# A change to a kernel

A Trainium2 kernel in raw Bass. Each change is traced through the code before it is run; then its result is given, and at the end why.

## The inputs

From the reference program:

~~~python
kernel_name = 'mk_decoder_preln_d1_seqx_r8_3d35d0'
~~~

The reference program's inputs, by name, type and shape:

~~~text
x: float32 [64, 128, 128]
ctx_1024: float32 [64, 120, 128]
mask_Bx1xS2x1_bk0: bool [64, 1, 120, 1]
L0_attn_W_DQ: float32 [128, 32]
L0_attn_W_UQ: float32 [32, 128]
L0_attn_W_QR: float32 [32, 64]
L0_attn_W_DKV: float32 [128, 32]
L0_attn_W_UK: float32 [32, 128]
L0_attn_W_UV: float32 [32, 128]
L0_attn_W_KR: float32 [128, 4]
L0_attn_W_O: float32 [128, 128]
L0_xattn_q1W: float32 [128, 128]
L0_xattn_w1W: float32 [128, 128]
L0_xattn_o1W: float32 [128, 128]
L0_xattn_q2W: float32 [128, 128]
L0_xattn_w2W: float32 [128, 128]
L0_xattn_o2W: float32 [128, 128]
L0_xattn_ffW1: float32 [128, 512]
L0_xattn_ffb1: float32 [512]
L0_xattn_ffW2: float32 [512, 128]
L0_xattn_ffb2: float32 [128]
L0_xattn_g1: float32 [128]
L0_xattn_b1: float32 [128]
L0_xattn_g2: float32 [128]
L0_xattn_b2: float32 [128]
L0_xattn_g3: float32 [128]
L0_xattn_b3: float32 [128]
L0_ffn_router_w: float32 [16, 128]
L0_ffn_router_b: float32 [16]
L0_ffn_expert_w: float32 [16, 128, 128]
~~~

## The kernel

This version passes the check below. Parts that the changes do not touch are left out, as marked.

~~~python
import math
from contextlib import ExitStack
import numpy as np
import concourse.bass as bass
from concourse import mybir
F32 = mybir.dt.float32
F16 = mybir.dt.float16
BF16 = mybir.dt.bfloat16
U8 = mybir.dt.uint8
ALU = mybir.AluOpType
ACT = mybir.ActivationFunctionType
AX = mybir.AxisListType.X
B, S, D = 64, 128, 128
SC = 120
H, DH, DR, DL = 16, 8, 4, 32
FF = 4 * D
E, TOPK = 16, 6
NJ, NG = 4, H // 4
QW = 4
NQ = B // QW
# ... lines 21 to 27 stand in the diff
MQ, MK, MV, MR = 0, H * DH, 2 * H * DH, 3 * H * DH
MEND = MR + H * DR + DR
ROWS_MLA = 2 * (DH + DR)
MLA, SA, CA = 0, 1, 2
LEAD = 16
class Signal:
    def __init__(self, sem, base=0):
        self.sem, self.base = sem, LEAD + base
    def at(self, n):
        return self.base + n
def apart(eng):
    eng.nop(nofuse=True)
def decoder_kernel(nc, a, out):
    ctx = ExitStack()
    with ctx:
        def sb(name, shape, dt=F32):
            return ctx.enter_context(nc.sbuf_tensor(name, shape, dt))
# ... lines 45 to 48 left out
        X = sb("X", [128, B, D])
        Y = sb("Y", [128, B, D])
        T = sb("T", [128, B, 128])
        L = sb("L", [128, B, E])
        id32 = sb("id32", [128, 128])
        id16 = sb("id16", [128, 128], F16)
        idb = sb("idb", [128, 128], BF16)
        cosT = sb("cosT", [128, DR])
        nsin = sb("nsin", [128, DR // 2])
        psin = sb("psin", [128, DR // 2])
# ... lines 59 to 65 stand in the diff
        w_uq = sb("w_uq", [DL, H * DH + H * DR])
        w_ukv = sb("w_ukv", [DL, 2 * H * DH])
        w_mla = sb("w_mla", [128, MEND])
        w_raw = sb("w_raw", [128, 4, D])
        w_x1 = sb("w_x1", [128, 2, D])
        w_x2 = sb("w_x2", [128, 2, D])
        w_o = sb("w_o", [128, 3, D])
# ... lines 73 to 76 left out
        gb = sb("gb", [128, 6, D])
# ... lines 78 to 88 left out
        st6 = sb("st6", [128, 2, 6])
        mv = sb("mv", [128, 2, 2])
        veps = sb("veps", [128, 2])
        rstd = sb("rstd", [128, 2])
        xn = sb("xn", [128, 2, D])
        cx = sb("cx", [SC, 2, D])
        xnT = sb("xnT", [128, 2, 256])
# ... lines 96 to 99 left out
        QK = sb("QK", [128, 2, 3, H, 32], F16)
        QKT = sb("QKT", [128, 2, 3, NG, 128], F16)
        V = sb("V", [128, 2, H, 32])
        negm = sb("negm", [128, 2, NJ, 32], BF16)
        mT = sb("mT", [128, 2, 128], BF16)
        nmr = sb("nmr", [128, 2, SC], BF16)
        P = sb("P", [128, 2, NJ, NG, 128])
        OT = sb("OT", [128, 2, NG * 128])
        rden = sb("rden", [128, 2, H])
        O = sb("O", [128, 2, D])
        OTT = sb("OTT", [128, 2, 128])
        st6c = sb("st6c", [128, 2, 6])
        mvc = sb("mvc", [128, 2, 2])
        vepsc = sb("vepsc", [128, 2])
        rstdc = sb("rstdc", [128, 2])
        r0 = sb("r0", [128, 2, D])
        r1 = sb("r1", [128, 2, D])
        r2 = sb("r2", [128, 2, D])
        SS = ps("SS", [128, NJ, NG, 128])
        B0 = ps("B0", [128, 512])
        B1 = ps("B1", [128, 2, NG, 128], F16)
        B2 = ps("B2", [128, 512])
# ... lines 122 to 127 stand in the diff
        s_init, s_small = sem("init_done"), sem("small_transposed")
        s_wt, s_wtc, s_wf, s_wfc = (sem(n) for n in
                                    ("wd_transposed", "wd_copied", "wf_product", "wf_copied"))
        s_mr, s_prep2, s_prep = sem("mask_terms"), sem("later_weights_ready"), sem("weights_ready")
        per_batch = {
# ... lines 133 to 139 stand in the diff
            "took": (1, 1, 1), "statsc": (0, 1, 1), "aggrc": (0, 1, 1), "vepsc": (0, 1, 1),
            "rstdc": (0, 1, 1), "nrm": (0, 1, 1), "gain": (0, 1, 1), "done": (0, 1, 1)}
        attn_sem = {n: sem(f"attn_{n}") for n in per_batch}
        sems = [{n: Signal(attn_sem[n], B * sum(c[:k])) for n, c in per_batch.items()} for k in range(3)]
        s_ctx = [sem("ctx_loaded0"), sem("ctx_loaded1")]
        NW2 = 4 + 2 + 4 + 6 + 3
        block = ctx.enter_context(nc.Block())
        def pe_step(pe, p, norm, proj, soft, vals, outp):
            q = 1 - p
# ... lines 149 to 154 stand in the diff
                for u in range(2):
                    for g in range(NG):
                        for j in (2 * u, 2 * u + 1):
                            if k == MLA:
                                r = slice(32 * j, 32 * j + ROWS_MLA)
                                pe.matmul(SS[:, j, g, :], QKT[r, p, 1, g, :], QKT[r, p, 0, g, :],
                                          start=True, stop=False)
                                mm = pe.matmul(SS[:, j, g, :], QKT[r, p, 2, g, :], QKT[r, p, 0, g, :],
                                               start=False, stop=True)
                            else:
                                r = slice(32 * j, 32 * j + 32)
                                pe.matmul(SS[0:nk, j, g, :], sel[32 * j:32 * j + NG, g, 0:nk],
                                          mT[32 * j:32 * j + NG, p, :], start=True, stop=False)
# ... lines 168 to 197 stand in the diff
                pe.transpose(B3[:, 0:128], xn[:, q, :], id32[:]).then_inc(m["xnT_ps"].sem, 1)
# ... lines 199 to 221 stand in the diff
                pe.wait_ge(m["xnT"].sem, m["xnT"].at(s + 2))
                pe.wait_ge(m["lo"].sem, m["lo"].at(s + 1))
                if k == MLA:
                    pe.matmul(B0[:, 0:MEND], xnT[:, q, 0:128], w_mla[:], start=True, stop=True
                              ).then_inc(m["proj"].sem, 1)
                elif k == SA:
                    pe.matmul(B0[:, 0:256], xnT[:, q, 0:128], w_x1[:].rearrange("p a n -> p (a n)"),
                              start=True, stop=True).then_inc(m["proj"].sem, 1)
                else:
# ... lines 231 to 251 stand in the diff
                pe.wait_ge(m["lo"].sem, m["lo"].at(s + 2))
                if outp:
                    pe.wait_ge(sems[outp[0]]["took"].sem, sems[outp[0]]["took"].at(outp[1] - 1))
                for t in range(2):
                    n = 128 if t == 0 else nk
                    for g in range(NG):
                        mm = pe.transpose(B1[:, t, g, 0:n],
                                          QK[0:n, q, t, 4 * g:4 * g + 4, :].rearrange("t h r -> t (h r)"),
                                          id16[0:n, 0:n])
                mm.then_inc(m["qkT_ps"].sem, 1)
# ... lines 262 to 282 stand in the diff
                m, nk = sems[k], SC if k == CA else S
                act.wait_ge(m["ST"].sem, m["ST"].at(2 * s + u + 1))
                act.wait_ge(m["PV"].sem, m["PV"].at(s - 1))
                o = P[0:nk, p, 2 * u:2 * u + 2].rearrange("k j g q -> k (j g q)")
                src = SS[0:nk, 2 * u:2 * u + 2].rearrange("k j g q -> k (j g q)")
                if k == CA:
                    apart(act)
                    act.activation(o, src, ACT.Exp, bias=maskbias[:, bass.ds(s, 1)], scale=SCALE_X
                                   ).then_inc(m["exp"].sem, 1)
# ... lines 292 to 319 stand in the diff
                                   B0[:, 0:MV].rearrange("t (a h d) -> t a h d", a=2, d=DH),
                                   ACT.Copy).then_inc(m["hi"].sem, 1)
                    act.activation(V[:, q, :, 0:DH], B0[:, MV:MR].rearrange("t (h d) -> t h d", d=DH),
                                   ACT.Copy).then_inc(m["v"].sem, 1)
                else:
                    qv = B0[:, 0:128].rearrange("t (h o d) -> t h o d", o=1, d=DH).broadcast_to([128, H, 2, DH])
                    act.activation(QK[:, q, 0, :, 0:2 * DH].rearrange("t h (r d) -> t h r d", r=2), qv,
                                   ACT.Copy).then_inc(m["hi"].sem, 1)
                    if k == CA:
                        act.wait_ge(m["lo"].sem, m["lo"].at(s))
# ... lines 330 to 332 left out
                    act.activation(V[0:nk, q, :, 0:DH], B0[0:nk, 128:256].rearrange("t (h d) -> t h d", d=DH),
                                   ACT.Copy).then_inc(m["v"].sem, 1)
                    if k == CA:
                        act.wait_ge(m["kf"].sem, m["kf"].at(s + 2))
                        src = kf[0:nk, q, :]
                    else:
                        src = B0[0:nk, 128:256]
# ... lines 340 to 354 stand in the diff
                m = sems[MLA]
                v.wait_ge(m["exp"].sem, m["exp"].at(2 * s + u + 1))
                for j in (2 * u, 2 * u + 1):
                    ins = v.scalar_tensor_tensor(P[:, p, j], P[:, p, j], P_LO,
# ... lines 359 to 364 stand in the diff
                for u in range(2):
                    v.wait_ge(m["S"].sem, m["S"].at(2 * s + u + 1))
                    v.wait_ge(m["mT_ps"].sem, m["mT_ps"].at(s - 1))
                    v.tensor_reduce(negm[:, p, 2 * u:2 * u + 2, 0:NG], SS[:, 2 * u:2 * u + 2, :, 0:nk],
                                    AX, ALU.max, negate=True).then_inc(m["max"].sem, 1)
            if outp:
                k, s = outp
                m, i = sems[k], s - 2
                v.wait_ge(m["wo"].sem, m["wo"].at(s - 1))
                if k == MLA:
                    v.tensor_tensor(X[:, i, :], B1f[:, 0:128], X[:, i, :], ALU.add).then_inc(m["took"].sem, 1)
                else:
                    v.wait_ge(m["nrm"].sem, m["nrm"].at(s - 3))
# ... lines 378 to 422 stand in the diff
                v.wait_ge(m["hi"].sem, m["hi"].at((1 if k == MLA else 2) * (s + 2)))
                v.wait_ge(m["v"].sem, m["v"].at(s + 2))
                if k == MLA:
                    x = B0[:, MR:MEND].rearrange("t (h d) -> t h d", d=DR)
                    x2 = B0[:, MR:MEND].rearrange("t (h c e) -> t h c e", e=2, c=DR // 2)
                    y2 = rt2[:, q].rearrange("t h (c e) -> t h c e", e=2)
                    n = [128, H + 1, DR // 2]
# ... lines 430 to 432 left out
                    v.tensor_tensor(y2[:, :, :, 1], x2[:, :, :, 0], psin[:].unsqueeze(1).broadcast_to(n),
                                    ALU.mult).then_inc(m["t1"].sem, 1)
# ... lines 435 to 438 left out
                    v.wait_ge(m["lo"].sem, m["lo"].at(s))
                    v.tensor_tensor(rr[:, q], rt1[:, q], rt2[:, q], ALU.add).then_inc(m["rot"].sem, 1)
# ... lines 441 to 444 left out
                    v.tensor_copy(QK[:, q, 1, :, DH:DH + DR], kr).then_inc(m["rhi"].sem, 1)
# ... lines 446 to 448 left out
                    v.tensor_tensor(QK[:, q, 1, :, 2 * DH + DR:ROWS_MLA], kr, QK[:, q, 1, :, DH:DH + DR],
                                    ALU.subtract).then_inc(m["lo"].sem, 1)
                else:
                    ksrc = kf[0:nk, q, :] if k == CA else B0[0:nk, 128:256]
                    bc = lambda z, n: z.rearrange("t (h o d) -> t h o d", o=1, d=DH).broadcast_to([n, H, 2, DH])
                    v.tensor_tensor(QK[:, q, 0, :, 2 * DH:32].rearrange("t h (r d) -> t h r d", r=2),
                                    bc(B0[:, 0:128], 128),
                                    QK[:, q, 0, :, 0:2 * DH].rearrange("t h (r d) -> t h r d", r=2),
                                    ALU.subtract)
# ... lines 458 to 510 stand in the diff
                v.wait_ge(m["rstd"].sem, m["rstd"].at(s + 3))
                v.wait_ge(m["xnT_ps"].sem, m["xnT_ps"].at(s + 1))
                if k == SA:
# ... lines 514 to 524 stand in the diff
                k, s = norm
                m = sems[k]
                if isinstance(s, int):
                    po.wait_ge(sems[SA]["done"].sem, sems[SA]["done"].at(s + 3))
# ... lines 529 to 543 stand in the diff
                po.wait_ge(m["aggrc"].sem, m["aggrc"].at(s - 1))
                po.wait_ge(m["rstdc"].sem, m["rstdc"].at(s - 3))
                apart(po)
                po.tensor_scalar(vepsc[:, p:p + 1], mvc[:, p, 1:2], LN_EPS, None, ALU.add
                                 ).then_inc(m["vepsc"].sem, 1)
                po.wait_ge(m["vepsc"].sem, m["vepsc"].at(s - 1))
                po.wait_ge(m["nrm"].sem, m["nrm"].at(s - 3))
                po.tensor_tensor(rstdc[:, p:p + 1], vepsc[:, p:p + 1], neghalf[:, 1:2], ALU.pow
                                 ).then_inc(m["rstdc"].sem, 1)
            if norm and norm[0] != CA:
                k, s = norm
                m = sems[k]
                po.wait_ge(m["aggr"].sem, m["aggr"].at(s + 3))
                po.wait_ge(m["rstd"].sem, m["rstd"].at(s + 1))
                apart(po)
                po.tensor_scalar(veps[:, p:p + 1], mv[:, p, 1:2], LN_EPS, None, ALU.add).then_inc(m["veps"].sem, 1)
                po.wait_ge(m["veps"].sem, m["veps"].at(s + 3))
                po.wait_ge(m["xn"].sem, m["xn"].at(s + 1))
                po.tensor_tensor(rstd[:, p:p + 1], veps[:, p:p + 1], neghalf[:, 1:2], ALU.pow
                                 ).then_inc(m["rstd"].sem, 1)
            if norm and norm[0] == SA:
                k, s = norm
                m = sems[k]
                po.wait_ge(m["xn"].sem, m["xn"].at(s + 3))
                apart(po)
                po.tensor_copy(Y[:, s + 2, :], xn[:, p, :]).then_inc(m["nm"].sem, 1)
            if norm and norm[0] == CA:
                k, s = norm
                m = sems[k]
                po.wait_ge(m["S"].sem, m["S"].at(2 * (s + 1)))
                apart(po)
                po.tensor_copy(nmr[:, p, :], mask_terms[:, s + 2, :]).then_inc(m["nm"].sem, 1)
# ... lines 576 to 601 left out
        NHC = FF // 128
# ... lines 603 to 616 left out
        def mlp_pool_step(po, s, p, runs):
            q = 1 - p
            if runs(1):
                po.wait_ge(f["yT_ps"].sem, f["yT_ps"].at(s))
                po.tensor_copy(yb[:, q], Y[:, bass.ds(QW * (s + 1), QW), :]).then_inc(f["y"].sem, 1)
            if runs(-1):
                for ag, ve, rs in (("ag", "ve", "rs"), ("ag2", "ve2", "rs2")):
                    po.wait_ge(f[ag].sem, f[ag].at(s))
                    apart(po)
                    po.tensor_scalar(ve4[:], mv8[:, :, 1], LN_EPS, None, ALU.add).then_inc(f[ve].sem, 1)
# ... lines 627 to 629 left out
        def mlp_pe_step(pe, s, p, runs):
            q = 1 - p
            if runs(1):
# ... lines 633 to 635 left out
                for b in range(QW):
                    mm = pe.transpose(B0[:, b * 128:(b + 1) * 128], yb[:, q, b, :], id32[:])
                mm.then_inc(f["yT_ps"].sem, 1)
            if runs(-1):
                pe.wait_ge(f["o"].sem, f["o"].at(s))
                pe.wait_ge(f["r"].sem, f["r"].at(s - 1))
                for b in range(QW):
                    mm = pe.transpose(B3[:, b * 128:(b + 1) * 128], oT[:, q, b * 128:(b + 1) * 128], id32[:])
                mm.then_inc(f["b_ps"].sem, 1)
# ... lines 645 to 650 left out
            if runs(-2):
                pe.wait_ge(f["n2"].sem, f["n2"].at(s - 1))
                pe.wait_ge(f["t"].sem, f["t"].at(s - 2))
                for b in range(QW):
                    mm = pe.transpose(B1f[:, b * 128:(b + 1) * 128], t2[:, b, :], id32[:])
                mm.then_inc(f["t_ps"].sem, 1)
            if runs(0):
                pe.wait_ge(f["o"].sem, f["o"].at(s))
                for c in range(NHC):
                    pe.wait_ge(f["h"].sem, f["h"].at(NHC * s + c + 1))
                    mm = pe.matmul(B2[:], w_f2[:, c, :], hT[:, p, c, :], start=(c == 0), stop=(c == NHC - 1))
                mm.then_inc(f["o_ps"].sem, 1)
            if runs(-2):
# ... lines 664 to 668 left out
                for b in range(QW):
                    mm = pe.matmul(B0[:, b * E:(b + 1) * E], tT[:, p, b * 128:(b + 1) * 128], w_r[:],
                                   start=True, stop=True)
                mm.then_inc(f["l_ps"].sem, 1)
# ... lines 673 to 768 left out
        def moe_gates(v, s, p):
# ... lines 770 to 794 left out
            v.tensor_scalar(g6[:, :, 1], g6[:, :, 0], MOE_EPS, None, ALU.add).then_inc(e["s6e"].sem, 1)
            v.wait_ge(e["s6e"].sem, e["s6e"].at(s + 1))
            v.reciprocal(g6[:, :, 2], g6[:, :, 1]).then_inc(e["r6"].sem, 1)
            v.wait_ge(e["r6"].sem, e["r6"].at(s + 1))
            v.tensor_tensor(gsel[:], graw[:], bc(g6[:, :, 2]), ALU.mult).then_inc(e["g1"].sem, 1)
            v.wait_ge(e["g1"].sem, e["g1"].at(s + 1))
            v.tensor_reduce(g6[:, :, 3], gsel[:], AX, ALU.add).then_inc(e["ga"].sem, 1)
# ... lines 802 to 805 left out
            v.reciprocal(g6[:, :, 1], g6[:, :, 0]).then_inc(e["gr"].sem, 1)
            v.wait_ge(e["gr"].sem, e["gr"].at(s + 1))
            v.wait_ge(e["sc"].sem, e["sc"].at(QW * (s - 1)))
            v.tensor_tensor(gate[:, p], gsel[:], bc(g6[:, :, 1]), ALU.mult).then_inc(e["gate"].sem, 1)
# ... lines 810 to 842 left out
        def moe_pool_step(po, s, p, runs):
# ... lines 844 to 848 left out
            if runs(0):
                for b in range(QW):
# ... lines 851 to 853 left out
                    po.tensor_tensor(padd[:, b2], sc[:, b2, 0:4], sc[:, b2, 4:8], ALU.add).then_inc(e["p1"].sem, 1)
# ... lines 855 to 859 left out
                    po.tensor_tensor(psum3[:, b2], padd[:, b2, 0], padd[:, b2, 1], ALU.add).then_inc(e["p3"].sem, 1)
        def moe_dve_step(v, s, p, runs):
            if runs(1):
                moe_logits(v, s + 1)
            if runs(0):
                v.wait_ge(e["gate"].sem, e["gate"].at(s + 1))
                for b in range(QW):
# ... lines 867 to 869 left out
                    for x in range(ND):
                        src = bank(b2, x // 4)[:, x % 4 * D:(x % 4 + 1) * D]
# ... lines 872 to 883 left out
                    v.scalar_tensor_tensor(ob[:, b2, :], acc[:, b2, (ND - 1) % 2, :], epsT[:, p, b:b + 1],
                                           psum3[:, b2], ALU.add, ALU.add).then_inc(e["out"].sem, 1)
            elif runs(1):
                moe_gates(v, s + 1, 1 - p)
        def moe_store(sp):
# ... lines 889 to 893 left out
            for b2 in range(2):
                sp.wait_ge(e_st[b2], 16 * (B // 2))
        @block.vector
        def _(v):
            v.memset(QK[:].rearrange("p a t h r -> p (a t h r)").bitcast(F32), 0.0)
            v.memset(V[:], 0.0).then_inc(s_init, 1)
# ... lines 900 to 906 stand in the diff
            v.tensor_copy(id16[:], id32[:])
            v.tensor_copy(idb[:], id32[:])
            v.tensor_copy(sel[:], sel32[:].unsqueeze(2).broadcast_to([128, NG, 128])).then_inc(s_init, 1)
            v.wait_ge(s_wt, 1)
            v.tensor_copy(w_dT[:, 0, :], B0[0:DL, 0:128])
# ... lines 912 to 915 left out
            v.tensor_copy(w_mla[:, MK:MR], B3[:, 0:256]).then_inc(s_prep, 1)
# ... lines 917 to 932 left out
            for k in (SA, CA):
                seam(v, dve_step, k)
                if k == SA:
                    v.wait_ge(sems[MLA]["took"].sem, sems[MLA]["took"].at(B))
                steady(v, dve_step, k)
            seam(v, dve_step, CA + 1)
            v.wait_ge(sems[CA]["done"].sem, sems[CA]["done"].at(B))
# ... lines 940 to 942 left out
        def warm_up(pe, k):
            pe.wait_ge(sems[k]["lo"].sem, sems[k]["lo"].at(3))
# ... lines 945 to 947 left out
        def _(pe):
# ... lines 949 to 951 left out
            pe.transpose(B0[0:DL, 128:256], w_dqkv[:, DL:2 * DL], id32[:]).then_inc(s_wt, 1)
            pe.wait_ge(s_wtc, 1)
            pe.matmul(B2[:, 0:192], w_dT[:, 0, :], w_uq[:], start=True, stop=True)
            pe.matmul(B3[:, 0:256], w_dT[:, 1, :], w_ukv[:], start=True, stop=True).then_inc(s_wf, 1)
# ... lines 956 to 960 left out
            pe.wait_ge(sems[MLA]["lo"].sem, sems[MLA]["lo"].at(B - 1))
            pe.transpose(B0[0:SC, 320:320 + B], mask_f[:], id32[0:B, 0:B])
            pe.transpose(B0[:, 256:256 + E], w_rt[:], id32[0:E, 0:E]).then_inc(s_small, 1)
# ... lines 964 to 969 left out
            pe.wait_ge(sems[CA]["done"].sem, sems[CA]["done"].at(B))
# ... lines 971 to 974 left out
        def _(act):
# ... lines 976 to 979 left out
            for k in (SA, CA):
                seam(act, act_step, k)
                if k == SA:
                    act.activation(mask_terms[:].rearrange("p b t -> p (b t)"),
                                   mask_rows[:].rearrange("p b t -> p (b t)"),
                                   ACT.Copy, scale=MASKED).then_inc(s_mr, 1)
                steady(act, act_step, k)
            seam(act, act_step, CA + 1)
            act.wait_ge(sems[CA]["done"].sem, sems[CA]["done"].at(B))
# ... lines 989 to 992 left out
        def _(po):
# ... lines 994 to 1004 left out
            po.wait_ge(sems[CA]["done"].sem, sems[CA]["done"].at(B))
# ... lines 1006 to 1084 left out
~~~

## The check

Each version is built for the chip and then run in the instruction-level simulator with its race detector on. The run must end, and the outputs must be finite and agree with the reference within bounds. A version can fail by a data race, a semaphore race, a deadlock, NaN or inf, wrong values, a read of memory that it has not written, or a refusal by the build. The simulator fills memory that was never written with NaN and refuses most reads of bytes that still belong to an earlier tile.

## Change 1, to the kernel above

~~~diff
--- before.py
+++ after.py
@@ -21,7 +21,7 @@
 LN_EPS = 1e-5
 MOE_EPS = 1e-10
 CLIP = 80.0
-MASKED = -1e9
+MASKED = -998244352.0
 SCALE_MLA = 1.0 / math.sqrt(DH + DR)
 SCALE_X = 1.0 / math.sqrt(DH)
 P_LO = math.exp(-CLIP * SCALE_MLA)
@@ -59,7 +59,7 @@
         causal = sb("causal", [128, 128])
         sel32 = sb("sel32", [128, NG])
         sel = sb("sel", [128, NG, 128], BF16)
-        onesb = sb("onesb", [128, 128], BF16)
+        mean = sb("mean", [128, 128], BF16)
         neghalf = sb("neghalf", [128, 4])
         w_dqkv = sb("w_dqkv", [128, 2 * DL])
         w_dT = sb("w_dT", [DL, 2, 128])
@@ -122,6 +122,7 @@
         B3 = ps("B3", [128, 512])
         B1f = B1[:].rearrange("r t g k -> r (t g k)").bitcast(F32)
         B3b = B3[:, 256:320].bitcast(BF16)
+        B3k = B3[:, 128:384].bitcast(F16)
         s_x0, s_x1 = sem("x_first"), sem("x_rest")
         s_c, s_w, s_w2, s_m = (sem(n) for n in
                                ("consts_loaded", "mla_weights_loaded", "weights_loaded", "mask_loaded"))
@@ -133,7 +134,7 @@
             "stats": (1, 1, 0), "aggr": (1, 1, 0), "veps": (1, 1, 0), "rstd": (1, 1, 0), "xn": (1, 1, 1),
             "xnT_ps": (1, 1, 1), "xnT": (1, 1, 1), "proj": (1, 1, 1), "v": (1, 1, 1), "kf": (0, 0, 1),
             "hi": (1, 2, 2), "lo": (1, 1, 1), "t1": (1, 0, 0), "rot": (1, 0, 0), "rhi": (1, 0, 0),
-            "kb": (1, 0, 0), "qkT_ps": (2, 1, 1), "qkT_ps2": (1, 0, 0), "qkT": (1, 1, 1), "nm": (0, 1, 1),
+            "kb": (1, 0, 0), "kbT_ps": (1, 0, 0), "kbT": (1, 0, 0), "qkT_ps": (1, 1, 1), "qkT": (1, 1, 1), "nm": (0, 1, 1),
             "S": (0, 2, 2), "max": (0, 2, 2), "mT_ps": (0, 1, 1), "mT": (0, 1, 1), "ST": (2, 2, 2),
             "exp": (2, 2, 2), "clip": (2, 0, 0), "PV": (1, 1, 1), "OT": (1, 1, 1), "OTt": (1, 1, 1),
             "rden": (1, 1, 1), "O": (1, 1, 1), "O_ps": (1, 1, 1), "OTT": (1, 1, 1), "wo": (1, 1, 1),
@@ -149,6 +150,7 @@
             def score_pass(k, s, m, nk):
                 if k == MLA:
                     pe.wait_ge(m["qkT"].sem, m["qkT"].at(s + 1))
+                    pe.wait_ge(m["kbT"].sem, m["kbT"].at(s + 1))
                     pe.wait_ge(m["exp"].sem, m["exp"].at(2 * s))
                 else:
                     pe.wait_ge(m["mT"].sem, m["mT"].at(s + 1))
@@ -168,30 +170,18 @@
                                 mm = pe.matmul(SS[0:nk, j, g, :], QKT[r, p, 1, g, 0:nk], QKT[r, p, 0, g, :],
                                                start=False, stop=True)
                     mm.then_inc(m["ST"].sem, 1)
-            if soft and soft[0] != MLA:
-                k, s = soft
-                m, nk = sems[k], SC if k == CA else S
-                pe.wait_ge(m["qkT"].sem, m["qkT"].at(s + 1))
-                if k == CA:
-                    pe.wait_ge(m["nm"].sem, m["nm"].at(s + 1))
-                pe.wait_ge(m["exp"].sem, m["exp"].at(2 * s))
-                for u in range(2):
-                    for g in range(NG):
-                        for j in (2 * u, 2 * u + 1):
-                            r = slice(32 * j, 32 * j + 32)
-                            if k == CA:
-                                pe.matmul(SS[:, j, g, 0:nk], onesb[32 * j:32 * j + 1, :],
-                                          nmr[32 * j:32 * j + 1, p, :], start=True, stop=False)
-                            mm = pe.matmul(SS[:, j, g, 0:nk], QKT[r, p, 0, g, :], QKT[r, p, 1, g, 0:nk],
-                                           start=(k != CA), stop=True)
-                    mm.then_inc(m["S"].sem, 1)
-            if soft and soft[0] == MLA:
-                score_pass(*soft, sems[MLA], S)
             if proj:
                 k, s = proj
                 m, nk = sems[k], SC if k == CA else S
                 pe.wait_ge(m["xn"].sem, m["xn"].at(s + 2))
-                pe.wait_ge(m["OTT"].sem, m["OTT"].at(s - 1))
+                pe.wait_ge(m["xnT"].sem, m["xnT"].at(s + 1))
+                if k == MLA:
+                    pe.wait_ge(m["kbT"].sem, m["kbT"].at(s + 1))
+                if k == SA and isinstance(s, int):
+                    pe.wait_ge(sems[MLA]["kbT"].sem, sems[MLA]["kbT"].at(B))
+                if k != MLA:
+                    pe.wait_ge(m["mT"].sem, m["mT"].at(s))
+                pe.wait_ge(m["OTT"].sem, m["OTT"].at(s - 2))
                 if k == CA:
                     pe.wait_ge(s_ctx[q], 8 * (s + 1 - q) + 16)
                     pe.transpose(B3[:, 128:128 + nk], cx[:, q, :], id32[0:nk, 0:nk])
@@ -199,23 +189,35 @@
             if outp:
                 k, s = outp
                 m = sems[k]
-                pe.wait_ge(m["OTT"].sem, m["OTT"].at(s - 1))
-                pe.wait_ge(m["qkT"].sem, m["qkT"].at(s + 1 if proj or soft else B))
-                pe.matmul(B1f[:, 0:128], OTT[:, p, :], w_o[:, k, :], start=True, stop=True
-                          ).then_inc(m["wo"].sem, 1)
-            if vals:
-                k, s = vals
+                pe.wait_ge(m["O"].sem, m["O"].at(s - 1))
+                if not proj:
+                    pe.wait_ge(m["OTT"].sem, m["OTT"].at(s - 2))
+                    pe.wait_ge(m["mT"].sem, m["mT"].at(B if not soft else s))
+                    pe.wait_ge(m["xnT"].sem, m["xnT"].at(B))
+                pe.transpose(B3[:, 384:512], O[:, p, :], id32[:]).then_inc(m["O_ps"].sem, 1)
+            if soft and soft[0] != MLA:
+                k, s = soft
                 m, nk = sems[k], SC if k == CA else S
-                pe.wait_ge(m["v"].sem, m["v"].at(s))
-                pe.wait_ge(m["O"].sem, m["O"].at(s - 1))
+                pe.wait_ge(m["qkT"].sem, m["qkT"].at(s + 1))
+                if k == SA and isinstance(s, int):
+                    pe.wait_ge(sems[MLA]["exp"].sem, sems[MLA]["exp"].at(2 * B))
+                if k == CA:
+                    pe.wait_ge(m["nm"].sem, m["nm"].at(s + 1))
                 for u in range(2):
-                    pe.wait_ge((m["clip"] if k == MLA else m["exp"]).sem, (m["clip"] if k == MLA else m["exp"]).at(2 * s + u - 1))
+                    pe.wait_ge(m["exp"].sem, m["exp"].at(2 * s + u - 1))
+                    if k == CA:
+                        for j in (2 * u, 2 * u + 1):
+                            pe.matmul(SS[:, j, :, 0:nk], mean[:],
+                                      nmr[:, p, :].unsqueeze(1).broadcast_to([128, NG, nk]),
+                                      start=True, stop=False)
                     for g in range(NG):
                         for j in (2 * u, 2 * u + 1):
-                            mm = pe.matmul(B2[32 * j:32 * j + 32, g * 128:(g + 1) * 128],
-                                           V[0:nk, q, 4 * g + j, :], P[0:nk, q, j, g, :],
-                                           start=True, stop=True)
-                mm.then_inc(m["PV"].sem, 1)
+                            r = slice(32 * j, 32 * j + 32)
+                            mm = pe.matmul(SS[:, j, g, 0:nk], QKT[r, p, 0, g, :], QKT[r, p, 1, g, 0:nk],
+                                           start=(k != CA), stop=True)
+                    mm.then_inc(m["S"].sem, 1)
+            if soft and soft[0] == MLA:
+                score_pass(*soft, sems[MLA], S)
             if proj:
                 k, s = proj
                 m, nk = sems[k], SC if k == CA else S
@@ -231,21 +233,36 @@
                     pe.matmul(B0[:, 0:128], xnT[:, q, 0:128], w_x2[:, 0, :], start=True, stop=True)
                     pe.matmul(B0[0:nk, 128:256], xnT[:, q, 128:128 + nk], w_x2[:, 1, :],
                               start=True, stop=True).then_inc(m["proj"].sem, 1)
+            if outp:
+                k, s = outp
+                m = sems[k]
+                pe.wait_ge(m["OTT"].sem, m["OTT"].at(s - 1))
+                if soft:
+                    pe.wait_ge(sems[soft[0]]["qkT"].sem, sems[soft[0]]["qkT"].at(soft[1] + 1))
+                pe.matmul(B1f[:, 0:128], OTT[:, p, :], w_o[:, k, :], start=True, stop=True
+                          ).then_inc(m["wo"].sem, 1)
+            if vals:
+                k, s = vals
+                m, nk = sems[k], SC if k == CA else S
+                done = m["clip"] if k == MLA else m["exp"]
+                pe.wait_ge(m["v"].sem, m["v"].at(s))
+                pe.wait_ge(m["O"].sem, m["O"].at(s - 1))
+                for u in range(2):
+                    pe.wait_ge(done.sem, done.at(2 * s + u - 1))
+                    for g in range(NG):
+                        for j in (2 * u, 2 * u + 1):
+                            mm = pe.matmul(B2[32 * j:32 * j + 32, g * 128:(g + 1) * 128],
+                                           V[0:nk, q, 4 * g + j, :], P[0:nk, q, j, g, :],
+                                           start=True, stop=True)
+                mm.then_inc(m["PV"].sem, 1)
             if soft and soft[0] != MLA:
                 k, s = soft
                 m = sems[k]
                 pe.wait_ge(m["max"].sem, m["max"].at(2 * s + 2))
-                pe.wait_ge(m["xnT"].sem, m["xnT"].at(s + 2 if proj else B))
+                pe.wait_ge(m["xnT"].sem, m["xnT"].at(s + 2 if proj and proj[0] == k else B))
+                if outp:
+                    pe.wait_ge(sems[outp[0]]["OTT"].sem, sems[outp[0]]["OTT"].at(outp[1] - 1))
                 pe.transpose(B3b, negm[:, p].rearrange("t j r -> t (j r)"), idb[:]).then_inc(m["mT_ps"].sem, 1)
-            if vals:
-                k, s = vals
-                m = sems[k]
-                pe.wait_ge(m["OT"].sem, m["OT"].at(s))
-                for g in range(NG):
-                    mm = pe.transpose(B2[:, g * 128:(g + 1) * 128], OT[:, q, g * 128:(g + 1) * 128], id32[:])
-                mm.then_inc(m["OTt"].sem, 1)
-            if soft and soft[0] != MLA:
-                score_pass(*soft, sems[soft[0]], SC if soft[0] == CA else S)
             if proj:
                 k, s = proj
                 m, nk = sems[k], SC if k == CA else S
@@ -262,21 +279,22 @@
             if vals:
                 k, s = vals
                 m = sems[k]
-                pe.wait_ge(m["O"].sem, m["O"].at(s))
-                if soft and soft[0] != MLA:
-                    pe.wait_ge(sems[soft[0]]["mT"].sem, sems[soft[0]]["mT"].at(soft[1] + 1))
-                elif proj:
-                    pe.wait_ge(sems[proj[0]]["xnT"].sem, sems[proj[0]]["xnT"].at(proj[1] + 2))
-                pe.transpose(B3[:, 0:128], O[:, q, :], id32[:]).then_inc(m["O_ps"].sem, 1)
+                pe.wait_ge(m["OT"].sem, m["OT"].at(s))
+                for g in range(NG):
+                    mm = pe.transpose(B2[:, g * 128:(g + 1) * 128], OT[:, q, g * 128:(g + 1) * 128], id32[:])
+                mm.then_inc(m["OTt"].sem, 1)
+            if soft and soft[0] != MLA:
+                score_pass(*soft, sems[soft[0]], SC if soft[0] == CA else S)
             if proj and proj[0] == MLA:
                 k, s = proj
                 m = sems[k]
-                pe.wait_ge(m["qkT_ps2"].sem, m["qkT_ps2"].at(s + 2))
                 pe.wait_ge(m["kb"].sem, m["kb"].at(s + 2))
+                if outp:
+                    pe.wait_ge(m["OTT"].sem, m["OTT"].at(s - 1))
                 for g in range(NG):
-                    mm = pe.transpose(B1[:, 0, g, :],
+                    mm = pe.transpose(B3k[:, g * 128:(g + 1) * 128],
                                       QK[:, q, 2, 4 * g:4 * g + 4, :].rearrange("t h r -> t (h r)"), id16[:])
-                mm.then_inc(m["qkT_ps"].sem, 1)
+                mm.then_inc(m["kbT_ps"].sem, 1)
         def act_step(act, p, norm, proj, soft, vals, outp):
             q = 1 - p
             def exps(k, s, u):
@@ -292,28 +310,31 @@
                 else:
                     act.activation(o, src, ACT.Exp, scale=SCALE_MLA if k == MLA else SCALE_X
                                    ).then_inc(m["exp"].sem, 1)
-            if soft and soft[0] == MLA:
-                exps(*soft, 0)
             if proj:
                 k, s = proj
                 m, nk = sems[k], SC if k == CA else S
                 act.wait_ge(m["xnT_ps"].sem, m["xnT_ps"].at(s + 2))
+                if outp:
+                    act.wait_ge(sems[outp[0]]["O_ps"].sem, sems[outp[0]]["O_ps"].at(outp[1] - 1))
                 act.wait_ge(m["proj"].sem, m["proj"].at(s))
                 n = 128 + nk if k == CA else 128
                 act.activation(xnT[:, q, 0:n], B3[:, 0:n], ACT.Copy).then_inc(m["xnT"].sem, 1)
+            if outp:
+                k, s = outp
+                m = sems[k]
+                act.wait_ge(m["O_ps"].sem, m["O_ps"].at(s - 1))
+                act.wait_ge(m["wo"].sem, m["wo"].at(s - 3))
+                act.activation(OTT[:, p, :], B3[:, 384:512], ACT.Copy).then_inc(m["OTT"].sem, 1)
             if soft and soft[0] == MLA:
-                exps(*soft, 1)
-            if vals:
-                k, s = vals
-                m = sems[k]
-                act.wait_ge(m["PV"].sem, m["PV"].at(s))
-                act.wait_ge(m["OTt"].sem, m["OTt"].at(s - 2))
-                act.activation(OT[:, q, :], B2[:], ACT.Copy).then_inc(m["OT"].sem, 1)
+                for u in range(2):
+                    exps(*soft, u)
             if proj:
                 k, s = proj
                 m, nk = sems[k], SC if k == CA else S
                 act.wait_ge(m["proj"].sem, m["proj"].at(s + 2))
-                act.wait_ge(m["qkT_ps"].sem, m["qkT_ps"].at(2 * s if k == MLA else s))
+                act.wait_ge(m["qkT_ps"].sem, m["qkT_ps"].at(s))
+                if k == MLA:
+                    act.wait_ge(m["kb"].sem, m["kb"].at(s))
                 act.wait_ge(m["PV"].sem, m["PV"].at(s))
                 if k == MLA:
                     act.activation(QK[:, q, 0:2, :, 0:DH],
@@ -340,15 +361,29 @@
                     act.activation(QK[0:nk, q, 1].rearrange("t h (r z d) -> t h r z d", r=2, z=2)[:, :, :, 0, :],
                                    src.rearrange("t (h o d) -> t h o d", o=1, d=DH).broadcast_to([nk, H, 2, DH]),
                                    ACT.Copy).then_inc(m["hi"].sem, 1)
+            if vals:
+                k, s = vals
+                m = sems[k]
+                act.wait_ge(m["PV"].sem, m["PV"].at(s))
+                act.wait_ge(m["OTt"].sem, m["OTt"].at(s - 2))
+                act.activation(OT[:, q, :], B2[:], ACT.Copy).then_inc(m["OT"].sem, 1)
+            if proj and proj[0] == MLA:
+                k, s = proj
+                m = sems[k]
+                act.wait_ge(m["lo"].sem, m["lo"].at(s + 2))
+                act.wait_ge(m["kbT_ps"].sem, m["kbT_ps"].at(s))
+                h = DH + DR
+                act.activation(QK[:, q, 2, :, 0:h], QK[:, q, 1, :, h:2 * h], ACT.Copy)
+                act.activation(QK[:, q, 2, :, h:2 * h], QK[:, q, 1, :, 0:h], ACT.Copy).then_inc(m["kb"].sem, 1)
             if soft and soft[0] != MLA:
                 for u in range(2):
                     exps(*soft, u)
-            if vals:
-                k, s = vals
-                m = sems[k]
-                act.wait_ge(m["O_ps"].sem, m["O_ps"].at(s))
-                act.wait_ge(m["wo"].sem, m["wo"].at(s - 2))
-                act.activation(OTT[:, q, :], B3[:, 0:128], ACT.Copy).then_inc(m["OTT"].sem, 1)
+            if proj and proj[0] == MLA:
+                k, s = proj
+                m = sems[k]
+                act.wait_ge(m["kbT_ps"].sem, m["kbT_ps"].at(s + 2))
+                act.wait_ge(m["ST"].sem, m["ST"].at(2 * s))
+                act.activation(QKT[:, q, 2].rearrange("r g k -> r (g k)"), B3k, ACT.Copy).then_inc(m["kbT"].sem, 1)
         def dve_step(v, p, norm, proj, soft, vals, outp):
             q = 1 - p
             def clip(s, u):
@@ -359,6 +394,23 @@
                                                  causal[:].unsqueeze(1).broadcast_to([128, NG, 128]),
                                                  ALU.max, ALU.min)
                 ins.then_inc(m["clip"].sem, 1)
+            if norm and norm[0] != CA:
+                k, s = norm
+                m = sems[k]
+                if k == SA and isinstance(s, int):
+                    v.wait_ge(sems[MLA]["took"].sem, sems[MLA]["took"].at(s + 3))
+                v.wait_ge(m["aggr"].sem, m["aggr"].at(s + 1))
+                apart(v)
+                v.bn_stats(st6[:, p, :], X[:, s + 2, :]).then_inc(m["stats"].sem, 1)
+            if norm and norm[0] != CA:
+                k, s = norm
+                m = sems[k]
+                v.wait_ge(m["stats"].sem, m["stats"].at(s + 3))
+                v.wait_ge(m["xn"].sem, m["xn"].at(s + 1))
+                apart(v)
+                v.bn_aggr(mv[:, p, :], st6[:, p, :]).then_inc(m["aggr"].sem, 1)
+            if soft and soft[0] == MLA:
+                clip(soft[1], 0)
             if soft and soft[0] != MLA:
                 k, s = soft
                 m, nk = sems[k], SC if k == CA else S
@@ -378,45 +430,6 @@
                     if k == SA:
                         v.wait_ge(m["nm"].sem, m["nm"].at(s - 1))
                     v.tensor_tensor(r0[:, p, :], B1f[:, 0:128], Y[:, i, :], ALU.add).then_inc(m["took"].sem, 1)
-            if soft and soft[0] == MLA:
-                clip(soft[1], 0)
-                clip(soft[1], 1)
-            if soft and soft[0] != MLA:
-                k, s = soft
-                m = sems[k]
-                v.wait_ge(m["mT_ps"].sem, m["mT_ps"].at(s + 1))
-                v.wait_ge(m["ST"].sem, m["ST"].at(2 * s - 2))
-                v.tensor_copy(mT[:, p, :], B3b).then_inc(m["mT"].sem, 1)
-            if outp and outp[0] != MLA:
-                k, s = outp
-                m = sems[k]
-                v.wait_ge(m["took"].sem, m["took"].at(s - 1))
-                v.wait_ge(m["aggrc"].sem, m["aggrc"].at(s - 3))
-                apart(v)
-                v.bn_stats(st6c[:, p, :], r0[:, p, :]).then_inc(m["statsc"].sem, 1)
-            if vals:
-                k, s = vals
-                m = sems[k]
-                v.wait_ge(m["OTt"].sem, m["OTt"].at(s))
-                v.wait_ge(m["O"].sem, m["O"].at(s - 2))
-                ot = B2[:].rearrange("t (h r) -> t h r", r=32)
-                v.reciprocal(rden[:, q, :], ot[:, :, DH]).then_inc(m["rden"].sem, 1)
-            if outp and outp[0] != MLA:
-                k, s = outp
-                m = sems[k]
-                v.wait_ge(m["statsc"].sem, m["statsc"].at(s - 1))
-                v.wait_ge(m["nrm"].sem, m["nrm"].at(s - 3))
-                apart(v)
-                v.bn_aggr(mvc[:, p, :], st6c[:, p, :]).then_inc(m["aggrc"].sem, 1)
-            if vals:
-                k, s = vals
-                m = sems[k]
-                v.wait_ge(m["rden"].sem, m["rden"].at(s))
-                v.wait_ge(m["O_ps"].sem, m["O_ps"].at(s - 2))
-                o = (O[:, q, :].rearrange("t (h d) -> t h d", d=DH) if k == MLA
-                     else O[:, q, :].rearrange("t (d h) -> t h d", d=DH))
-                v.tensor_tensor(o, ot[:, :, 0:DH], rden[:, q, :].unsqueeze(2).broadcast_to([128, H, DH]),
-                                ALU.mult).then_inc(m["O"].sem, 1)
             if proj:
                 k, s = proj
                 m, nk = sems[k], SC if k == CA else S
@@ -458,53 +471,32 @@
                     kv = QK[0:nk, q, 1].rearrange("t h (r z d) -> t h r z d", r=2, z=2)
                     v.tensor_tensor(kv[:, :, :, 1, :], bc(ksrc, nk), kv[:, :, :, 0, :],
                                     ALU.subtract).then_inc(m["lo"].sem, 1)
-            if outp and outp[0] != MLA:
-                k, s = outp
-                m = sems[k]
-                v.wait_ge(m["rstdc"].sem, m["rstdc"].at(s - 1))
-                v.wait_ge(m["gain"].sem, m["gain"].at(s - 3))
-                v.tensor_scalar(r1[:, p, :], r0[:, p, :], mvc[:, p, 0:1], rstdc[:, p:p + 1],
-                                ALU.subtract, ALU.mult).then_inc(m["nrm"].sem, 1)
-            if norm and norm[0] != CA:
-                k, s = norm
-                m = sems[k]
-                if k == SA and isinstance(s, int):
-                    v.wait_ge(sems[MLA]["took"].sem, sems[MLA]["took"].at(s + 3))
-                v.wait_ge(m["aggr"].sem, m["aggr"].at(s + 1))
-                apart(v)
-                v.bn_stats(st6[:, p, :], X[:, s + 2, :]).then_inc(m["stats"].sem, 1)
-            if outp and outp[0] != MLA:
-                k, s = outp
-                m = sems[k]
-                v.wait_ge(m["nrm"].sem, m["nrm"].at(s - 1))
-                v.wait_ge(m["done"].sem, m["done"].at(s - 3))
-                v.tensor_tensor(r2[:, p, :], r1[:, p, :], gb[:, 2 * (k - 1), :], ALU.mult
-                                ).then_inc(m["gain"].sem, 1)
-            if norm and norm[0] != CA:
-                k, s = norm
-                m = sems[k]
-                v.wait_ge(m["stats"].sem, m["stats"].at(s + 3))
-                v.wait_ge(m["xn"].sem, m["xn"].at(s + 1))
-                apart(v)
-                v.bn_aggr(mv[:, p, :], st6[:, p, :]).then_inc(m["aggr"].sem, 1)
-            if outp and outp[0] != MLA:
-                k, s = outp
-                m = sems[k]
-                v.wait_ge(m["gain"].sem, m["gain"].at(s - 1))
-                v.tensor_tensor(Y[:, s - 2, :], r2[:, p, :], gb[:, 2 * (k - 1) + 1, :], ALU.add
-                                ).then_inc(m["done"].sem, 1)
+            if soft and soft[0] == MLA:
+                clip(soft[1], 1)
+            if soft and soft[0] != MLA:
+                k, s = soft
+                m = sems[k]
+                v.wait_ge(m["mT_ps"].sem, m["mT_ps"].at(s + 1))
+                v.wait_ge(m["ST"].sem, m["ST"].at(2 * s - 2))
+                v.tensor_copy(mT[:, p, :], B3b).then_inc(m["mT"].sem, 1)
             if proj:
                 k, s = proj
                 m, nk = sems[k], SC if k == CA else S
-                v.wait_ge(m["qkT_ps"].sem, m["qkT_ps"].at(2 * s + 3 if k == MLA else s + 2))
+                v.wait_ge(m["qkT_ps"].sem, m["qkT_ps"].at(s + 2))
                 v.wait_ge(m["ST"].sem, m["ST"].at(2 * s))
-                dst = QKT[:, q].rearrange("r t g k -> r (t g k)")
-                src = B1[:].rearrange("r t g k -> r (t g k)")
                 if k == CA:
                     v.tensor_copy(QKT[:, q, 0].rearrange("r g k -> r (g k)"), B1[:, 0].rearrange("r g k -> r (g k)"))
                     v.tensor_copy(QKT[:, q, 1, :, 0:nk], B1[:, 1, :, 0:nk]).then_inc(m["qkT"].sem, 1)
                 else:
-                    v.tensor_copy(dst[:, 0:1024], src).then_inc((m["qkT_ps2"] if k == MLA else m["qkT"]).sem, 1)
+                    v.tensor_copy(QKT[:, q, 0:2].rearrange("r t g k -> r (t g k)"),
+                                  B1[:].rearrange("r t g k -> r (t g k)")).then_inc(m["qkT"].sem, 1)
+            if outp and outp[0] != MLA:
+                k, s = outp
+                m = sems[k]
+                v.wait_ge(m["took"].sem, m["took"].at(s - 1))
+                v.wait_ge(m["aggrc"].sem, m["aggrc"].at(s - 3))
+                apart(v)
+                v.bn_stats(st6c[:, p, :], r0[:, p, :]).then_inc(m["statsc"].sem, 1)
             if norm and norm[0] != CA:
                 k, s = norm
                 m = sems[k]
@@ -514,11 +506,49 @@
                     v.wait_ge(m["nm"].sem, m["nm"].at(s + 1))
                 v.tensor_scalar(xn[:, p, :], X[:, s + 2, :], mv[:, p, 0:1], rstd[:, p:p + 1],
                                 ALU.subtract, ALU.mult).then_inc(m["xn"].sem, 1)
-            if proj and proj[0] == MLA:
-                k, s = proj
-                m = sems[k]
-                v.wait_ge(m["qkT_ps"].sem, m["qkT_ps"].at(2 * s + 4))
-                v.tensor_copy(dst[:, 1024:1536], src[:, 0:512]).then_inc(m["qkT"].sem, 1)
+            if outp and outp[0] != MLA:
+                k, s = outp
+                m = sems[k]
+                v.wait_ge(m["statsc"].sem, m["statsc"].at(s - 1))
+                v.wait_ge(m["nrm"].sem, m["nrm"].at(s - 3))
+                apart(v)
+                v.bn_aggr(mvc[:, p, :], st6c[:, p, :]).then_inc(m["aggrc"].sem, 1)
+            if vals:
+                k, s = vals
+                m = sems[k]
+                v.wait_ge(m["OTt"].sem, m["OTt"].at(s))
+                v.wait_ge(m["O"].sem, m["O"].at(s - 2))
+                ot = B2[:].rearrange("t (h r) -> t h r", r=32)
+                v.reciprocal(rden[:, q, :], ot[:, :, DH]).then_inc(m["rden"].sem, 1)
+            if vals:
+                k, s = vals
+                m = sems[k]
+                v.wait_ge(m["rden"].sem, m["rden"].at(s))
+                v.wait_ge(m["O_ps"].sem, m["O_ps"].at(s - 2))
+                o = (O[:, q, :].rearrange("t (h d) -> t h d", d=DH) if k == MLA
+                     else O[:, q, :].rearrange("t (d h) -> t h d", d=DH))
+                v.tensor_tensor(o, ot[:, :, 0:DH], rden[:, q, :].unsqueeze(2).broadcast_to([128, H, DH]),
+                                ALU.mult).then_inc(m["O"].sem, 1)
+            if outp and outp[0] != MLA:
+                k, s = outp
+                m = sems[k]
+                v.wait_ge(m["rstdc"].sem, m["rstdc"].at(s - 1))
+                v.wait_ge(m["gain"].sem, m["gain"].at(s - 3))
+                v.tensor_scalar(r1[:, p, :], r0[:, p, :], mvc[:, p, 0:1], rstdc[:, p:p + 1],
+                                ALU.subtract, ALU.mult).then_inc(m["nrm"].sem, 1)
+            if outp and outp[0] != MLA:
+                k, s = outp
+                m = sems[k]
+                v.wait_ge(m["nrm"].sem, m["nrm"].at(s - 1))
+                v.wait_ge(m["done"].sem, m["done"].at(s - 3))
+                v.tensor_tensor(r2[:, p, :], r1[:, p, :], gb[:, 2 * (k - 1), :], ALU.mult
+                                ).then_inc(m["gain"].sem, 1)
+            if outp and outp[0] != MLA:
+                k, s = outp
+                m = sems[k]
+                v.wait_ge(m["gain"].sem, m["gain"].at(s - 1))
+                v.tensor_tensor(Y[:, s - 2, :], r2[:, p, :], gb[:, 2 * (k - 1) + 1, :], ALU.add
+                                ).then_inc(m["done"].sem, 1)
         def pool_step(po, p, norm, proj, soft, vals, outp):
             q = 1 - p
             if norm and norm[0] == CA:
@@ -529,15 +559,6 @@
                 po.wait_ge(m["xnT_ps"].sem, m["xnT_ps"].at(s + 1))
                 apart(po)
                 po.tensor_copy(xn[:, p, :], Y[:, s + 2, :]).then_inc(m["xn"].sem, 1)
-            if proj and proj[0] == MLA:
-                k, s = proj
-                m = sems[k]
-                po.wait_ge(m["lo"].sem, m["lo"].at(s + 2))
-                po.wait_ge(m["qkT_ps"].sem, m["qkT_ps"].at(2 * s))
-                h = DH + DR
-                apart(po)
-                po.tensor_copy(QK[:, q, 2, :, 0:h], QK[:, q, 1, :, h:2 * h])
-                po.tensor_copy(QK[:, q, 2, :, h:2 * h], QK[:, q, 1, :, 0:h]).then_inc(m["kb"].sem, 1)
             if outp and outp[0] != MLA:
                 k, s = outp
                 m = sems[k]
@@ -900,7 +921,7 @@
             v.wait_ge(s_init, 1)
             v.memset(V[:, :, :, DH:DH + 1], 1.0)
             v.memset(negm[:], 0.0)
-            v.memset(onesb[:], 1.0)
+            v.memset(mean[:], 1.0 / 128)
             v.memset(neghalf[:], -0.5)
             v.memset(p18[:], -1.0)
             v.wait_ge(s_c, 16 * 6)
~~~

### Trace

1. The hunks in order.
- `MASKED` becomes -998244352.0. `onesb` becomes `mean`, also [128,128] bf16.
- New view `B3k` = B3 columns 128:384 as F16 (512 halves), overlapping `B3b` (256:320).
- Semaphores: `qkT_ps2` goes, `kbT_ps` and `kbT` come, MLA `qkT_ps` counts 1 per batch instead of 2.
- PE: a `kbT` wait in `score_pass`. The O transpose moves one step later, to B3[384:512] from `O[:, p]`. The first score pass moves behind the xn transpose and gets per-half exp waits and a `mean` matmul. `wo` and PV follow the projection. The third K form goes to B3k.
- ACT: OTT moves up with slot p, both exps come together, and the `kb` copies and the QKT slot 2 copy become ACT work.
- DVE: stats/aggr move to the front, the other blocks are reordered, and one qkT copy remains.
- Pool loses `kb`. The memset writes 1/128.

2. Mask numerics. 998244352 = 119·2^23, and 119 has seven bits, so bf16 holds it exactly. `mean` contracts 128 rows: each product is 119·2^16, and partial sums are 119·k·2^16 with k ≤ 128, exact in fp32. This equals the old single-row term only if all 128 rows of `mask_terms` agree. ACT scales all of `mask_rows[:]` and Pool copies all of `nmr[:, p, :]`, so every partition takes part. The load of `mask_rows` is left out.

3. Shape and bits of that matmul. The output `SS[:, j, :, 0:nk]` is 4×120 = 480 columns inside one 2 KiB bank, and the rhs is broadcast to [128,4,120]. `start=True` clears the bank, then sets bits on those 480 columns. The four later matmuls have `start=(k != CA)` = False, and on the chip they add, as the Trainium skill's PSUM page describes. `mean` is written by the setup memset before use, replacing `onesb` there.

4. Is SS free for the early score pass? Batch s, half u waits exp at 2s+u-1, which is batch s-1, half u: 2(s-1)+u+1. For s=5, u=0 that is 9, the first half of batch 4. At CA s=0 the shared semaphore has base B·4 = 256, so at(-1) names SA count 127, its last batch's first half, and at(0) names 128. SA's first batch also waits MLA exp 2B. Closed.

5. B3 is now shared by four uses. Could PE write it while ACT or DVE reads it?
- xn transpose, proj index s: `xnT.at(s + 1)` ends the previous xnT read, `kbT.at(s + 1)` the previous B3k read, `mT.at(s)` the previous B3b read, and `OTT.at(s - 2)` the previous O read. At the MLA→SA seam, `kbT` at B is waited. At SA→CA with s=-1, `mT.at(-1)` is SA count 63, the previous step's.
- O transpose: it follows the xn transpose, and ACT's xnT copy waits `O_ps` before reading B3. With no proj, the waits are on OTT at s-2, mT at s or B, and xnT at B.
- B3b transpose: waits xnT, plus OTT at the out index. In a seam where proj has another kind, PE has already waited the new kind's `xnT.at(s + 2)` at its projection.
- B3k transpose: PE has waited xnT at s+2 at the projection, then waits OTT at s-1. The next write waits kbT.
These close.

6. O and OTT slots. In step s, vals writes O[q] for batch s-1 while outp transposes O[p] for batch s-2 after `O.at(s - 1)`. Writing O[q] needs `O_ps.at(s - 2)`, batch s-3. That transpose is in step s-1. OTT[p] was last read by `wo` of batch s-4, count s-3, exactly the ACT wait. PE reads OTT[p] after OTT at s-1. Closed.

7. B1 and B1f. `wo` waits the soft batch's qkT at s+1, so B1 has been evacuated. The next qk transposes wait `took`. In final steps without proj, could `wo` overwrite B1f before the earlier took has read it? OTT at s-1 follows `O_ps`, which follows O at s-1, and DVE issued that O behind took of batch s-3. VectorE is a strict FIFO by the Trainium skill's TensorE page, and O also runs through DVE's later own waits. The order holds.

8. `kb` on ACT. `lo.at(s + 2)` on DVE comes after hi and rhi, so QK[q,1] is complete. `kbT_ps.at(s)` frees QK[q,2]. The next hi write into QK[q,0:2] waits qkT_ps at s and kb at s. Slices 0:12 and 12:24 lie inside 32. The copy of B3k to QKT[q,2] waits `ST.at(2 * s)`, the readers of batch s-1. ACT reads F16 from PSUM, which is legal, and PE transposes F16 into an F16 view in aligned unit-step runs. `score_pass` waits kbT at s+1. DVE now writes QKT slots 0:2 only, and B1 holds just those two.

9. Does an MLA step lock, middle trip s=10?
- PE: xn transpose (xn 12, from the previous step), O transpose (O 9), scores (qkT 11, kbT 11), projection (xnT 12), wo (OTT 9), PV (clip 19, 20), qk transposes (lo 12, took 9), OTt (OT 10), B3k (kb 12).
- ACT: xnT, OTT, exps, hi/v (PV 10), OT, kb (lo 12), kbT.
- DVE: stats, aggr, clip 0, took, lo, clip 1, qkT, xn, rden, O.
Each wait names an item earlier in another list. The MLA startup has at(0) and lower, met by LEAD if the semaphores start there; those lines are left out.

10. An SA/CA step. DVE max waits S, which precedes the projection on PE. PE's `max` wait for the mT transpose is met before took. lo needs hi, hi needs PV, and PV sits before the mT transpose. DVE mT comes after lo and feeds `score_pass`, which is after the qk transposes that need lo and took. In CA, Pool's nm for batch s+2 waits S 2(s+1), issued early. No cycle.

11. Stats moved ahead of took: SA's norm waits MLA took at s+3 on the same engine. Batch 0 needs count 1 while MLA outp is about B-3, and later counts stay near 60 behind. The wait before the steady SA loop is `at(B)`. Closed. st6 and mv keep their aggr and xn guards.

12. Last trips. With outp alone, mT B and xnT B were reached in earlier steps, and OTT s-2 is past. The MLP waits CA `done` at B, after DVE finished. Net one more semaphore; SBUF size is unchanged.

13. Left out: `warm_up`'s targets, the small transposes' consumers and the `mask_rows` load. The printed lines show no fault. The riskiest access is the B3k transpose beside the xn and O regions of the same bank, closed by `kbT.at(s + 1)`, `xnT.at(s + 2)` and `OTT.at(s - 1)`. The forecast is a pass, with a residual risk of a bank race at a seam.

Verdict before the run: it passes the check (chance of passing: 77 in 100).

### Result

The version deadlocked.

~~~text
DeadlockException: Deadlock detected!
simulate(): machine quiescent with 5 timeline(s) still parked — deadlock:
  Core 0: PL waits for DVE, DVE waits for PL.
  The program has branches, so an instruction said to be still to come may never run.
  Core 0: PL is stuck at I-6756 (RegisterAlu, just before kernel.py:568): attn_aggrc (Sem153) is 16 and must be >= 17. DVE I-597 (BNStatsAggregate, kernel.py:515) would add 1, but comes 3 instructions after I-592, where DVE is stuck; 11 more instructions would add to it.
  Core 0: DVE is stuck at I-592 (EventSemaphore, just before kernel.py:507): attn_rstd (Sem118) is 84 and must be >= 85. PL I-6773 (TensorTensor, kernel.py:583) would add 1, but comes 10 instructions after I-6756, where PL is stuck; 1 more instruction would add to it.
  Core 0: SP is stuck at I-7634 (FusedRegOps, just before kernel.py:1070): attn_xnT_ps (Sem120) is 84 and must be >= 145. PE I-3518 (Matmult, kernel.py:188) adds 1 on each pass of its loop, and PE is stuck in that loop at I-3636; 8 more instructions would add to it.
  Core 0: ACT is stuck at I-5618 (EventSemaphore, just before kernel.py:321): attn_xnT_ps (Sem120) is 84 and must be >= 85. PE I-3518 (Matmult, kernel.py:188) adds 1 on each pass of its loop, and PE is stuck in that loop at I-3636; 8 more instructions would add to it.
  Core 0: PE is stuck at I-3636 (EventSemaphore, just before kernel.py:188): attn_xn (Sem119) is 84 and must be >= 85. PL I-6824 (TensorCopy, kernel.py:561) would add 1, but comes 33 instructions after I-6756, where PL is stuck; 7 more instructions would add to it.
~~~

## Why change 1 failed

Another version passed the same check. Against the failing version:

~~~diff
--- before.py
+++ after.py
@@ -214,7 +214,7 @@
                         for j in (2 * u, 2 * u + 1):
                             r = slice(32 * j, 32 * j + 32)
                             mm = pe.matmul(SS[:, j, g, 0:nk], QKT[r, p, 0, g, :], QKT[r, p, 1, g, 0:nk],
-                                           start=(k != CA), stop=True)
+                                           start=(k != CA), stop=(k != CA or g == NG - 1))
                     mm.then_inc(m["S"].sem, 1)
             if soft and soft[0] == MLA:
                 score_pass(*soft, sems[MLA], S)
@@ -559,6 +559,17 @@
                 po.wait_ge(m["xnT_ps"].sem, m["xnT_ps"].at(s + 1))
                 apart(po)
                 po.tensor_copy(xn[:, p, :], Y[:, s + 2, :]).then_inc(m["xn"].sem, 1)
+            if norm and norm[0] != CA:
+                k, s = norm
+                m = sems[k]
+                po.wait_ge(m["aggr"].sem, m["aggr"].at(s + 3))
+                po.wait_ge(m["rstd"].sem, m["rstd"].at(s + 1))
+                apart(po)
+                po.tensor_scalar(veps[:, p:p + 1], mv[:, p, 1:2], LN_EPS, None, ALU.add).then_inc(m["veps"].sem, 1)
+                po.wait_ge(m["veps"].sem, m["veps"].at(s + 3))
+                po.wait_ge(m["xn"].sem, m["xn"].at(s + 1))
+                po.tensor_tensor(rstd[:, p:p + 1], veps[:, p:p + 1], neghalf[:, 1:2], ALU.pow
+                                 ).then_inc(m["rstd"].sem, 1)
             if outp and outp[0] != MLA:
                 k, s = outp
                 m = sems[k]
@@ -571,17 +582,6 @@
                 po.wait_ge(m["nrm"].sem, m["nrm"].at(s - 3))
                 po.tensor_tensor(rstdc[:, p:p + 1], vepsc[:, p:p + 1], neghalf[:, 1:2], ALU.pow
                                  ).then_inc(m["rstdc"].sem, 1)
-            if norm and norm[0] != CA:
-                k, s = norm
-                m = sems[k]
-                po.wait_ge(m["aggr"].sem, m["aggr"].at(s + 3))
-                po.wait_ge(m["rstd"].sem, m["rstd"].at(s + 1))
-                apart(po)
-                po.tensor_scalar(veps[:, p:p + 1], mv[:, p, 1:2], LN_EPS, None, ALU.add).then_inc(m["veps"].sem, 1)
-                po.wait_ge(m["veps"].sem, m["veps"].at(s + 3))
-                po.wait_ge(m["xn"].sem, m["xn"].at(s + 1))
-                po.tensor_tensor(rstd[:, p:p + 1], veps[:, p:p + 1], neghalf[:, 1:2], ALU.pow
-                                 ).then_inc(m["rstd"].sem, 1)
             if norm and norm[0] == SA:
                 k, s = norm
                 m = sems[k]
~~~

The deadlock is a two-engine wait cycle in SA's step s = 2, the first whose `outp` is SA's.

- `attn_rstd` must reach 85 = LEAD 16 + MLA's 64 + SA count 5 (`at(s + 3)`). It stands at 84.
- `attn_aggrc` must reach 17 = 16 + count 1 (`at(s - 1)`). It stands at 16.

Change 1 placed DVE's `xn` block, with `v.wait_ge(m["rstd"].sem, m["rstd"].at(s + 3))`, before `v.bn_aggr(mvc[:, p, :], st6c[:, p, :])`. Pool, which the change leaves alone in an SA step (it loses only the MLA `kb` block), first executes `po.wait_ge(m["aggrc"].sem, m["aggrc"].at(s - 1))`. Only after `rstdc` does it reach the `veps`/`rstd` block. Each engine therefore waits for an increment that stands later in the other's stream. PE, ACT and SP starve behind them.

In the starting kernel, DVE issued `bn_aggr(mvc...)` before the `xn` block, which made Pool's order safe.

The repair moves Pool's `veps`/`rstd` block ahead of the `aggrc` wait. This breaks the cycle and cures it. The changed `stop` flag is no part of it.

The rule comes from the code and the message: each engine executes its waits in order. A chip would hang too (not run), since the Trainium skill's page on debugging hangs names unsatisfiable semaphore waits as a cause.

The trace in hindsight. Step 10 failed. It closed the SA/CA step with "No cycle" after giving Pool only the `nm` wait, which it called "issued early". Step 9's lists had no Pool entry at all. That does no harm for MLA, where Pool's `outp` block is skipped, but the pattern was carried to SA without Pool's stream being written out.

What was assumed is that Pool supplies `rstd` whenever DVE asks. The printed `pool_step` has `po.wait_ge(m["aggrc"].sem, m["aggrc"].at(s - 1))` ahead of the `rstd` block. The diff shows DVE's `xn` block moved above `bn_aggr(mvc...)`. Entering SA's s = 2 with `aggrc` at 0 and needing 1, and `rstd` at 4 and needing 5, would have shown both engines waiting. Step 13's "The printed lines show no fault" was false for the same reason, since both orders are printed.

CA has no such cycle, because its norm needs no `rstd`. The bank race at a seam, named in step 13 as residual risk, did not appear in the message.

To carry over. When blocks are reordered on one engine of a software pipeline, write out the wait and increment order of every engine it exchanges semaphores with, including those whose order the change leaves alone, such as Pool here, for each phase and for the first step where a new `outp` block becomes active.
